# A change to a kernel

A Trainium2 kernel in raw Bass for eight cores. Each change is traced through the code before it is run; then its result is given, and at the end why.

## The inputs

The reference program's inputs, by name, type and shape, before any split over the cores:

~~~text
L0_attn_x: float32 [4, 1024, 256]
L0_attn_Wq: float32 [256, 256]
L0_attn_bq: float32 [256]
L0_attn_Wk: float32 [256, 256]
L0_attn_bk: float32 [256]
L0_attn_Wv: float32 [256, 256]
L0_attn_bv: float32 [256]
L0_attn_W1: float32 [256, 256]
L0_attn_b1: float32 [256]
L0_attn_W2: float32 [1024, 256]
L0_attn_b2: float32 [1024]
L0_attn_W3: float32 [256, 1024]
L0_attn_b3: float32 [256]
L0_ffn_Wq: float32 [256, 256]
L0_ffn_Wk: float32 [256, 256]
L0_ffn_Wv: float32 [256, 256]
L0_ffn_Wo: float32 [256, 256]
L0_ffn_g1: float32 [256]
L0_ffn_b1: float32 [256]
L0_ffn_g2: float32 [256]
L0_ffn_b2: float32 [256]
L0_ffn_Wg: float32 [256, 8]
L0_ffn_W1: float32 [8, 256, 128]
L0_ffn_W2: float32 [8, 128, 256]
~~~

## The kernel

This version passes the check below. Parts that the changes do not touch are left out, as marked.

~~~python
import math
from contextlib import ExitStack
import concourse.bass as bass
from concourse import mybir
ACT = mybir.ActivationFunctionType
ALU = mybir.AluOpType
AX = mybir.AxisListType
F32 = mybir.dt.float32
F32R = mybir.dt.float32r
BF16 = mybir.dt.bfloat16
U32 = mybir.dt.uint32
CORES = 8
P = 128
NB, S, D = 4, 1024, 256
HID = 1024
NH, DK = 16, 16
NE, EH = 8, 128
T = S // P
K = D // P
HALF = 512
C = S // HALF
TH = T // C
# ... lines 23 to 32 stand in the diff
class LayerNorm:
    def __init__(self, sb, nc, name, mhalf, groups, once=None, twice=0):
        tiles, self.groups, self.mhalf = groups[-1].stop, groups, mhalf
        self.columns = [[0] * (g < (len(groups) if once is None else once)) + [1] * (g < twice)
# ... lines 37 to 45 left out
    def tile_stats(self, dve, t, src):
        dve.bn_stats(self.stats[:, t, :], src).then_inc(self.stats_done, 1)
    def moments(self, dve, g):
# ... lines 49 to 54 left out
        for u in self.columns[g]:
            scale, add = ((1.0, LN_EPS), (1.0 + LN_EPS, LN_EPS * LN_EPS))[u]
            dve.tensor_scalar(self.spread[:, tiles, u], self.mean_var[:, tiles, 1], scale, add, ALU.mult, ALU.add)\
                .then_inc(self.spread_done, 1)
    def roots(self, pool, g):
        some, columns = self.groups[g], self.columns[g]
        tiles, factors = slice(some.start, some.stop), slice(columns[0], columns[-1] + 1)
        pool.wait_ge(self.spread_done, sum(len(c) for c in self.columns[:g + 1]))
# ... lines 63 to 67 left out
    def normalise(self, dve, t, dst, src, factor=0):
# ... lines 69 to 74 left out
def build(nc, a, out):
    with ExitStack() as ctx:
# ... lines 77 to 79 left out
        def region(*layers):
            held, buffers = [], []
            for layer in layers:
                held.append(sum(math.prod(shape[1:]) * size[dt] for _, shape, dt in layer))
            for layer in layers[:-1]:
                with ExitStack() as layer_ctx:
                    buffers += [layer_ctx.enter_context(nc.sbuf_tensor(*buffer)) for buffer in layer]
            buffers += [sb(*buffer) for buffer in layers[-1]]
            if held[-1] < max(held):
                sb(f"{layers[-1][0][0]}_room", [P, (max(held) - held[-1]) // 4])
            return buffers
        def weight_pair(name, shape):
            hi = sb(f"{name}_hi", shape, F32R)
            lo, raw = region([(f"{name}_lo", shape, F32R)], [(f"{name}_raw", shape, F32)])
            return (hi, lo), raw
        def flat(buffer):
            return buffer[:, :, :].rearrange("p a b -> p (a b)")
        def semaphore(name):
            return nc.alloc_semaphore(name)
        ident = sb("ident", [P, P])
        mhalf = sb("minus_half", [P, 2 * T])
# ... lines 101 to 109 stand in the diff
        w2, w3 = (w2_hi, w2_lo), (w3_hi, w3_lo)
        x_in = sb("x_in", [P, T, D])
        a_rows = x_in
        m_rows = x_in[:, 0:TH, :]
        y_rows = x_in[:, TH:T, :]
        tok = sb("tok", [P, T, D])
        qk, *u2 = region([("qk", [P, T, 2 * D], F32)], [(f"u2_{n}", [P, NE, D], F32R) for n in ("hi", "lo")])
        xn = qk[:, T // 2:T, :].rearrange("p t (u d) -> p (t u) d", u=2)
# ... lines 118 to 129 stand in the diff
        oT = [sb(f"oT_{n}", [P, K, HALF], F32R) for n in ("hi", "lo")]
        xfT = oT
        *h1T, rest32, vh, o_out = region([(f"h1T_{n}", [P, K, HALF], F32R) for n in ("hi", "lo")],
                                         [("rest32", [P, K, HALF], F32), ("vh", [P, 2, T, VW], F32),
                                          ("o_out", [P, 2, QUARTER], F32)])
        xf32 = rest32
        f32 = sb("f32", [P, 2, HALF])
        v32 = f32[:, :, :].rearrange("p n (u d) -> p n u d", u=2)
        bias_rows = sb("bias_rows", [P, TH, D])
        bqk_row, bv_row = flat(bias_rows)[:, 0:2 * D], bias_rows[:, 2:4, :]
        z = bias_rows
        b3_row = sb("b3_row", [P, D])
# ... lines 142 to 148 stand in the diff
        rnorm = sb("rnorm", [P, T, 2])
        rden = sb("rden", [P, T])
        inv_sum = sb("inv_sum", [P, 2, TH])
        banks = ctx.enter_context(nc.psum_tensor("banks", [P, 8, HALF], F32))
        X, Y = 0, 4
        maxima = sb("maxima", [P, 2, TH])
        wg = sb("wg", [P, K, NE])
        col = {n: sb(f"norm_{n}", [P, K]) for n in ("g1", "b1", "g2", "b2")}
        lane = sb("lane", [P, TH, NE])
# ... lines 158 to 165 left out
        picked = sb("picked", [P, 2, TH, NE])
        weighted = sb("weighted", [P, 2, TH, NE])
        cw = sb("cw", [P, TH, NE])
# ... lines 169 to 176 stand in the diff
        loaded = {n: semaphore(f"{n}_loaded") for n in weights}
        turn = {n: i for i, n in enumerate(weights)}
        hi_cut, first_cut, later_cut = (semaphore(f"weights_{n}") for n in ("hi_cut", "first_cut", "later_cut"))
        def load_weights(sp, n):
            sp.dma_start(weights[n][2][:, :, :], a[n].rearrange("(k p) n -> p k n", p=P))\
                .then_inc(loaded[n], 16)
        def cut_weights_hi(act, n):
            hi, lo, raw = weights[n]
            act.wait_ge(loaded[n], 16)
            act.activation(hi[:, :, :], raw[:, :, :], ACT.Copy).then_inc(hi_cut, 1)
        def cut_weights_lo(eng, n):
            hi, lo, raw = weights[n]
            eng.wait_ge(hi_cut, turn[n] + 1)
            eng.tensor_tensor(lo[:, :, :], raw[:, :, :], hi[:, :, :].bitcast(F32), ALU.subtract)\
                .then_inc(later_cut if turn[n] else first_cut, 1)
        def wait_weights(pe, n):
            if turn[n] == 0:
                pe.wait_ge(first_cut, 1)
            else:
                pe.wait_ge(later_cut, turn[n])
# ... lines 197 to 208 left out
        xT_ready, xT_hi, xT_lo = (semaphore(f"xT_{n}") for n in ("ready", "hi", "lo"))
# ... lines 210 to 214 left out
        qkT_ready, qkT_hi, qkT_lo = (semaphore(f"qkT_{n}") for n in ("ready", "hi", "lo"))
# ... lines 216 to 218 left out
        oT_ready, oT_hi, oT_lo = (semaphore(f"oT_{n}") for n in ("ready", "hi", "lo"))
        h3_ready, h3_biased, h3_normed = semaphore("h3_ready"), semaphore("h3_biased"), semaphore("h3_normed")
# ... lines 221 to 228 stand in the diff
        k_loaded = [semaphore(f"k_loaded{n}") for n in range(SLOTS)]
        shift_loaded = [semaphore(f"shift_loaded{n}") for n in range(SLOTS)]
        max_ready, max_read = semaphore("max_ready"), semaphore("max_read")
# ... lines 232 to 238 stand in the diff
        xfT_ready, xf_done, xf_hi, xf_lo = (semaphore(f"xf_{n}") for n in ("ready", "done", "hi", "lo"))
        gate_ready, choose, gap_exp_done = semaphore("gate_ready"), semaphore("choose"), semaphore("gap_exp_done")
# ... lines 241 to 251 left out
        def bank_of(n):
            if n < 2 * T:
                return X + n % 4
            for c in range(C):
# ... lines 256 to 258 left out
        AX_BANK = (X, Y + 2)
        UNITS = ((1, 0, 0, 2), (1, 1, 0, 3), (0, 0, 0, 0), (0, 1, 0, 1), (1, 0, 1, 2), (1, 1, 1, 3))
# ... lines 261 to 276 stand in the diff
        @block.sync
# ... lines 278 to 299 stand in the diff
            for dst, src in ((bqk_row[:, 0:D], a["bq"]), (bqk_row[:, D:2 * D], a["bk"]), (bv_row[:, 0, :], a["bv"]),
                             (bv_row[:, 1, :], a["bv"])):
                sp.dma_start(dst, src.to_broadcast([P, D])).then_inc(consts, 16)
            load_weights(sp, "WvT")
            sp.dma_start(b3_row[:, :], a["b3"].to_broadcast([P, D])).then_inc(consts, 16)
            for dst, src in ((b1_col, "b1"), (b2_col, "b2"), *((col[n], f"f{n}") for n in col)):
                sp.dma_start(dst[:, :], a[src]).then_inc(consts, 16)
            sp.dma_start(wg[:, :, :], a["Ug"].rearrange("(k p) n -> p k n", p=P)).then_inc(consts, 16)
            for n in ("W1T", "W2T", "W3T"):
                load_weights(sp, n)
            sp.wait_ge(v_ready, T // 2)
            for n in ("Uqk", "Uv", "U1"):
                load_weights(sp, n)
            sp.wait_ge(qkT_ready, 4 * K)
            load_weights(sp, "U2")
            sp.wait_ge(tile_ready, CUT_H1[1] + K)
# ... lines 316 to 342 stand in the diff
            sp.wait_ge(out_stored, 16 * TH)
        @block.gpsimd
        def _(pool):
            pool.memset(mhalf[:, :], -0.5).then_inc(ident_zeroed, 1)
            pool.memset(ident[:, :], 0.0).then_inc(ident_zeroed, 1)
            pool.wait_ge(ident_zeroed, 2)
            pool.affine_select(out=ident[:, :], in_=ident[:, :], compare_op=ALU.not_equal, fill=1.0, base=0,
# ... lines 350 to 355 left out
            pool.iota(lane[:, :, :], [[0, TH], [1, NE]], base=0, channel_multiplier=0,
                      allow_small_or_imprecise_dtypes=True).then_inc(prepared, 1)
# ... lines 358 to 363 left out
            for n in range(T // 4, T // 2):
                two = slice(2 * n, 2 * n + 2)
                pool.wait_ge(v_hi, n + 1)
                pool.tensor_tensor(v[1][:, two, 0:D], v32[:, n % 2, :, :], v[0][:, two, 0:D].bitcast(F32),
                                   ALU.subtract).then_inc(v_lo_rest, 1)
# ... lines 369 to 371 left out
                ln_out.roots(pool, g)
            for g in range(len(own_pairs)):
# ... lines 374 to 399 stand in the diff
            pool.memset(spread32[:, :, :], 0.0).then_inc(spread_set, 1)
            for n in range(2):
                pool.wait_ge(spread_set, n + 1)
                pool.affine_select(out=spread32[:, :, :], in_=spread32[:, :, :], compare_op=ALU.not_equal, fill=1.0,
                                   base=-NE * n, pattern=[[-1, NE], [0, P]], channel_multiplier=1)\
# ... lines 405 to 416 left out
        def _(act):
            def cut_hi(n, hi):
                act.wait_ge(f32_done, n + 1)
                act.activation(hi, f32[:, n % 2, :], ACT.Copy).then_inc(hi_done, 1)
            def make(n, bank, func, **kw):
# ... lines 422 to 425 left out
                act.activation(f32[:, n % 2, :], banks[:, bank, :], func, **kw).then_inc(f32_done, 1)
# ... lines 427 to 432 left out
            def values_hi(n):
                act.wait_ge(v_biased, n + 1)
                act.activation(v[0][:, 2 * n:2 * n + 2, 0:D], v32[:, n % 2, :, :], ACT.Copy).then_inc(v_hi, 1)
            def qk_transposed_hi(tiles):
                for n in tiles:
                    which, c, k = 1 - n // (C * K), n // K % 2, n % K
                    act.wait_ge(qkT_ready, n + 1)
                    act.activation((qT, kT)[which][0][:, k, HALF * c:HALF * c + HALF], banks[:, Y + n % 4, :],
                                   ACT.Copy).then_inc(qkT_hi, 1)
# ... lines 442 to 451 left out
            def o_transposed_hi(c):
                for k in range(K):
                    act.wait_ge(oT_ready, K * c + k + 1)
                    act.activation(oT[0][:, k, :], banks[:, Y + k, :], ACT.Copy).then_inc(oT_hi, 1)
# ... lines 456 to 501 left out
            def attention_input(c):
                for k in range(K):
                    n = CUT_A + K * c + k
# ... lines 505 to 518 stand in the diff
                               banks[:, AV_BANK[n], :].rearrange("p (u d) -> p u d", u=2), ACT.Copy)\
# ... lines 520 to 556 stand in the diff
            attention_hi(1)
            for k in range(K):
                act.wait_ge(xfT_ready, k + 1)
                act.activation(xf32[:, k, :], banks[:, k, :], ACT.Identity, bias=col["b2"][:, k:k + 1],
                               scale=col["g2"][:, k:k + 1]).then_inc(xf_done, 1)
            for k in range(K):
                act.wait_ge(xf_done, k + 1)
                act.activation(xfT[0][:, k, :], xf32[:, k, :], ACT.Copy).then_inc(xf_hi, 1)
            def lift(e):
                act.wait_ge(up_ready, e + 1)
                act.activation(lifted[:, e, :], banks[:, WIDE_BANK + e % 4, :], ACT.Relu).then_inc(up_lifted, 1)
            act.wait_ge(choose, 6)
            act.activation(gap_exp[:, :], gap[:, :], ACT.Exp).then_inc(gap_exp_done, 1)
            act.wait_ge(choose, 19)
            act.activation(cw_pair[:, :, 0:NE], cw[:, :, :], ACT.Copy).then_inc(cw_hi, 1)
            for n in range(NE + 4):
                if n < NE:
                    lift(n)
                if n >= 4:
                    act.wait_ge(up_weighed, n - 3)
                    act.activation(hidden[0][:, n - 4, :], lifted[:, n - 4, :], ACT.Copy).then_inc(up_hi, 1)
        @block.vector
        def _(dve):
            def cut_lo(n, hi, lo):
                dve.wait_ge(hi_done, n + 1)
                dve.tensor_tensor(lo, f32[:, n % 2, :], hi.bitcast(F32), ALU.subtract).then_inc(lo_done, 1)
# ... lines 583 to 585 left out
            def attention_rows(c):
                for t in halves[c]:
                    bank = banks[:, (Y, X)[c] + t % 4, :]
                    dve.wait_ge(o_ready, t + 1)
                    dve.reciprocal(rden[:, t:t + 1], bank[:, D:D + 1]).then_inc(den_inverted, 1)
# ... lines 591 to 593 left out
            def o_transposed_lo(c):
                for k in range(K):
                    dve.wait_ge(oT_hi, K * c + k + 1)
                    dve.tensor_tensor(oT[1][:, k, :], banks[:, Y + k, :], oT[0][:, k, :].bitcast(F32),
                                      ALU.subtract).then_inc(oT_lo, 1)
# ... lines 599 to 604 left out
            def values_lo(n):
                two = slice(2 * n, 2 * n + 2)
                dve.wait_ge(v_hi, n + 1)
                dve.tensor_tensor(v[1][:, two, 0:D], v32[:, n % 2, :, :], v[0][:, two, 0:D].bitcast(F32),
                                  ALU.subtract).then_inc(v_lo, 1)
# ... lines 610 to 614 left out
            def qk_transposed_lo(n):
                which, c, k = 1 - n // (C * K), n // K % 2, n % K
# ... lines 617 to 619 left out
                dve.tensor_tensor(dst[1][:, k, half], banks[:, Y + n % 4, :], dst[0][:, k, half].bitcast(F32),
                                  ALU.subtract).then_inc(qkT_lo, 1)
# ... lines 622 to 643 left out
            def attention_input_lo(c):
                for k in range(K):
                    half = slice(HALF * c, HALF * c + HALF)
# ... lines 647 to 657 stand in the diff
                for t in pairs[g]:
                    ln_in.tile_stats(dve, t, x_in[:, t, :])
# ... lines 660 to 664 left out
            def x_transposed_lo(c):
                half = slice(HALF * c, HALF * c + HALF)
                for k in range(K):
                    dve.wait_ge(xT_hi, K * c + k + 1)
                    dve.tensor_tensor(xT[1][:, k, half], banks[:, X + K * c + k, :], xT[0][:, k, half].bitcast(F32),
                                      ALU.subtract).then_inc(xT_lo, 1)
# ... lines 671 to 738 left out
            attention_input_lo(1)
            unit_rest(4)
# ... lines 741 to 790 stand in the diff
            dve.wait_ge(z_done, TH)
            for g, some in enumerate(own_pairs):
# ... lines 793 to 807 left out
            def after(step):
                dve.wait_ge(choose, step)
            def step(instruction):
# ... lines 811 to 841 left out
            dve.tensor_copy(cwT[:, :], banks[0:2 * NE, CWT_BANK, :]).then_inc(cwT_copied, 1)
# ... lines 843 to 846 left out
            for e in range(NE):
                dve.wait_ge(up_lifted, e + 1)
                dve.wait_ge(cw_spread, e + 1)
                dve.tensor_tensor(lifted[:, e, :], lifted[:, e, :], banks[:, CW_BANK[e % 3], :], ALU.mult).then_inc(up_weighed, 1)
# ... lines 851 to 870 left out
        def _(pe):
# ... lines 872 to 880 left out
            def transpose_qk(tiles):
                for n in tiles:
                    which, c, k = 1 - n // (C * K), n // K % 2, n % K
# ... lines 884 to 893 left out
            def scores(c, tiles):
                for kt in tiles:
# ... lines 896 to 900 left out
                    if kt == 0:
                        pe.wait_ge(qkT_lo, C * K + K * (c + 1))
# ... lines 903 to 906 left out
            def attend(c):
                for t in halves[c]:
                    bank, q = banks[:, (Y, X)[c] + t % 4, 0:D + 2], t % TH
# ... lines 910 to 956 left out
            def mlp_out(c, tiles):
                wait_weights(pe, "W3T")
                for t in tiles:
                    bank, q = banks[:, (X, Y)[c] + t % 4, 0:D], t % TH
# ... lines 961 to 1013 left out
            transpose_o(1)
            mlp_out(0, (0, 1))
# ... lines 1016 to 1022 stand in the diff
            def attention_input(c):
                for q in range(TH):
                    t = TH * c + q
                    if c == 1 and q >= 2:
                        fill(Y, FILL_ROWS[q - 2])
# ... lines 1028 to 1035 left out
            def project_unit(n):
                which, m, c, bank = UNITS[n]
                pe.wait_ge(lo_done, CUT_A + K * (c + 1))
                if n >= EARLY_UNITS:
                    pe.wait_ge(rest_done, n - EARLY_UNITS + 1)
                first = D * which + P * m
# ... lines 1042 to 1045 left out
            def project_values(n):
                if AV_BANK[n] >= Y:
                    pe.wait_ge(h3_biased, TH + n + 1)
                else:
                    pe.wait_ge(rest_done, n + 1)
# ... lines 1051 to 1062 left out
            for n in range(EARLY_UNITS):
                project_unit(n)
            attention_input(1)
            project_values(0)
            project_values(1)
            project_unit(4)
# ... lines 1069 to 1155 stand in the diff
            pe.wait_ge(exp_done, NH * T)
            pe.wait_ge(aoT_lo, K)
# ... lines 1158 to 1162 left out
            fill(GATE_BANK, 8)
# ... lines 1164 to 1211 left out
            pe.wait_ge(up_lifted, NE)
# ... lines 1213 to 1248 left out
    for core in range(CORES):
# ... lines 1250 to 1254 left out
~~~

## The check

Each version is built for the chip and then run in the instruction-level simulator with its race detector on. The run must end, and the outputs must be finite and agree with the reference within bounds. A version can fail by a data race, a semaphore race, a deadlock, NaN or inf, wrong values, a read of memory that it has not written, or a refusal by the build. The simulator fills memory that was never written with NaN and refuses most reads of bytes that still belong to an earlier tile. The race detector takes semaphore waits and drains, with what follows from them, as order. Queue order serves between TensorE's matmuls and transposes, except in the row-tile case below; on another engine it does not order a compute instruction's write after an earlier compute instruction's read, whatever the distance. It also counts as data races, when nothing orders them, two engines on one PSUM bank and 32-partition quadrant, reads included; two matmuls from different row tiles of one tiling mode into one bank and quadrant; and two Pool instructions in which different Q7 cores both read or both write the same 16 partitions, the cores being counted from each operand's start partition. A wait on an engine's compute instruction covers its earlier compute instructions. Most reads of SBUF or PSUM bytes last written under another tensor's name are refused, padding included.

## Change 1, to the kernel above

~~~diff
--- before.py
+++ after.py
@@ -23,10 +23,11 @@
 M2 = HID // P
 LN_EPS = 1e-5
 NORM_FLOOR = 1e-24
-PARTS = 3
-NPOS = 6
+PARTS = 2
+NPOS = 3
 STACK = NPOS * DK
 SHIFT_ROWS = 2
+ROWS = 64
 SLOTS = 4
 VW = 32
 QUARTER = HALF // 4
@@ -101,9 +102,9 @@
         (wqk, wqk_raw), (wv, wv_raw), (w1, w1_raw) = (weight_pair(n, [P, K, w])
                                                       for n, w in (("wqk", 2 * D), ("wv", D), ("w1", D)))
         uqk, uv, uo = wqk, wv, w1
-        w2_hi, k_stack = region([("w2_hi", [P, K, HID], F32R)], [("k_stack", [P, SLOTS, S], BF16)])
+        w2_hi, k_stack = region([("w2_hi", [P, K, HID], F32R)], [("k_stack", [P, SLOTS, HALF], F32R)])
         w2_lo, w2_raw, q_stack = region([("w2_lo", [P, K, HID], F32R)], [("w2_raw", [P, K, HID], F32)],
-                                        [("q_stack", [P, SLOTS, HALF], BF16)])
+                                        [("q_stack", [P, SLOTS, HALF], F32R)])
         w3_hi, o_rows = region([("w3_hi", [P, M2, D], F32R)], [("o_rows", [P, TH, D], F32)])
         w3_lo, w3_raw, *aoT = region([("w3_lo", [P, M2, D], F32R)], [("w3_raw", [P, M2, D], F32)],
                                      [("aoT_hi", [P, K, HALF], F32R), ("aoT_lo", [P, K, HALF], F32R)])
@@ -118,12 +119,12 @@
         u2_raw = xn
         (xT, u1_raw) = weight_pair("xT", [P, K, S])
         u1 = xT
-        *qT, k_parts, lifted = region([(f"qT_{n}", [P, K, S], F32R) for n in ("hi", "lo")],
-                                      [("k_parts", [P, K * PARTS, S], BF16)], [("lifted", [P, NE, HALF], F32)])
+        *qT, k_pair, lifted = region([(f"qT_{n}", [P, K, S], F32R) for n in ("hi", "lo")],
+                                      [("k_pair", [P, C * K * PARTS, HALF], F32R)], [("lifted", [P, NE, HALF], F32)])
         kT = [sb(f"kT_{n}", [P, K, S], F32R) for n in ("hi", "lo")]
         axT = kT
-        *v, rows_v, q_parts = region([(f"v_{n}", [P, T, D + 2], F32R) for n in ("hi", "lo")],
-                                     [("rows_v", [P, T, D], F32), ("q_parts", [P, K * PARTS, HALF], BF16)])
+        *v, rows_v, q_pair = region([(f"v_{n}", [P, T, D + 2], F32R) for n in ("hi", "lo")],
+                                     [("rows_v", [P, T, D], F32), ("q_pair", [P, K * PARTS, HALF], F32R)])
         *wide, probs = region([(f"wide_{n}", [P, M2, HALF], F32R) for n in ("hi", "lo")],
                               [("probs", [P, 2 * T, HALF], F32)])
         hidden = wide
@@ -142,7 +143,7 @@
         b1_col = sb("b1_col", [P, K])
         b2_col = sb("b2_col", [P, M2])
         squares = sb("squares", [P, 2, D])
-        neg_hi, neg_lo = (flat(squares)[0:TH, n * P:(n + 1) * P].bitcast(BF16)
+        neg_hi, neg_lo = (flat(squares)[0:TH, n * 2 * P:(n + 1) * 2 * P].bitcast(F32R)
                           .rearrange("r (u p) -> r u p", u=2) for n in range(2))
         ssq = sb("ssq", [P, T, 2])
         ssq_floor = sb("ssq_floor", [P, T, 2])
@@ -169,8 +170,8 @@
         cw_pair = sb("cw_pair", [P, TH, 2 * NE], F32R)
         cwT = flat(uv[0])[0:2 * NE, 0:HALF]
         spread32, spread = (flat(w)[0:2 * NE, :].rearrange("r (e p) -> r e p", e=NE) for w in (wqk_raw, uqk[1]))
-        q_dram = nc.dram_tensor("q_rows", [D, NPOS, HALF], BF16).ap()
-        k_dram = nc.dram_tensor("k_rows", [D, NPOS, S], BF16).ap()
+        q_dram = nc.dram_tensor("q_rows", [D, NPOS, HALF], F32).ap()
+        k_dram = [nc.dram_tensor(f"k_rows{c}", [D, NPOS, HALF], F32).ap() for c in range(C)]
         weights = {"WqkT": (*wqk, wqk_raw), "WvT": (*wv, wv_raw), "W1T": (*w1, w1_raw), "W2T": (*w2, w2_raw),
                    "W3T": (*w3, w3_raw), "Uqk": (*uqk, wqk_raw), "Uv": (*uv, wv_raw), "U1": (*u1, u1_raw),
                    "U2": (*u2, u2_raw), "Uo": (*uo, w1_raw)}
@@ -221,8 +222,7 @@
         x1_done = semaphore("x1_done")
         prepared, spread_set = semaphore("buffers_prepared"), semaphore("spread_set")
         a_normed, z_done = semaphore("a_normed"), semaphore("z_done")
-        part1_done, rest_done = semaphore("part1_done"), semaphore("rest_done")
-        part2_done, part3_done = semaphore("part2_done"), semaphore("part3_done")
+        unit_hi, rest_done = semaphore("unit_hi"), semaphore("rest_done")
         unit_ready = semaphore("unit_ready")
         av_ready, av_copied, vh_ready = semaphore("av_ready"), semaphore("av_copied"), semaphore("vh_ready")
         q_loaded = [semaphore(f"q_loaded{n}") for n in range(SLOTS)]
@@ -232,7 +232,7 @@
         neg_hi_done = semaphore("neg_hi_done")
         st_ready, exp_done, pv_done = semaphore("st_ready"), semaphore("exp_done"), semaphore("pv_done")
         o_copied = semaphore("o_copied")
-        o_turned, inv_done, o_divided = semaphore("o_turned"), semaphore("inv_done"), semaphore("o_divided")
+        inv_done = semaphore("inv_done")
         aoT_ready = semaphore("aoT_ready")
         aoT_hi, aoT_lo = semaphore("aoT_hi"), semaphore("aoT_lo")
         wo_ready, x2_done, m_normed = semaphore("wo_ready"), semaphore("x2_done"), semaphore("m_normed")
@@ -261,16 +261,36 @@
         EARLY_UNITS = 4
         AV_BANK = (4, 5, 0, 1)
         unit_stored = [semaphore(f"unit_stored{n}") for n in range(len(UNITS))]
-        def unit_parts(n):
+        def unit_pair(n):
             which, m, c, _ = UNITS[n]
-            return (q_parts, k_parts)[which][:, PARTS * m:PARTS * m + PARTS, HALF * c:HALF * c + HALF]
-        ST, PV, LAG = 4, 6, 3
+            first = PARTS * (K * c + m)
+            return (q_pair, k_pair)[which][:, first:first + PARTS, :]
+        ST, ST_BANKS, PV = 4, 3, 7
         WIDE_BANK, CW_BANK, GATE_BANK, CWT_BANK = 2, (0, 1, 6), 6, 7
-        HEAD0 = 2 * TH + 1
-        def step_base(j):
-            return HEAD0 + (TH + 1) * j
-        def transposed_step(j):
-            return TH + 1 if j == 0 else step_base(j - 1) + (2 if j - 1 < NH - 2 else 1)
+        def max_bank_turns():
+            yield from (("tile", 0, q) for q in range(TH))
+            yield from (("tile", 1, 0), ("maxima", 0), ("tile", 1, 1), ("tile", 1, 2))
+            for j in range(NH):
+                if j + 1 < NH:
+                    yield "tile", j + 1, TH - 1
+                if j + 2 < NH:
+                    yield "tile", j + 2, 0
+                if j + 1 < NH:
+                    yield "maxima", j + 1
+                if j + 2 < NH:
+                    yield "tile", j + 2, 1
+                if j > 0:
+                    yield "head", j - 1
+                if j + 2 < NH:
+                    yield "tile", j + 2, 2
+            yield "head", NH - 1
+        STEP = {turn: n + 1 for n, turn in enumerate(max_bank_turns())}
+        def max_bank(step):
+            return 2 * ((step - 1) % 2)
+        def key_tile(s):
+            return s // 2 + TH * (s % 2)
+        def group_rows(g, many):
+            return slice(ROWS * g, ROWS * g + many)
         xb = a["x"].rearrange("(t p) d -> p t d", p=P)
         outb = out.rearrange("(t p) d -> p t d", p=P)
         block = ctx.enter_context(nc.Block())
@@ -278,22 +298,29 @@
         def _(sp):
             def store_unit(n):
                 which, m, c, _ = UNITS[n]
-                own = unit_parts(n)
-                sources = ((own, own[:, 0:2, :], own[:, 0:1, :]) if which else
-                           (own[:, 0:1, :].to_broadcast([P, 3, HALF]), own[:, 1:2, :].to_broadcast([P, 2, HALF]),
-                            own[:, 2:3, :]))
-                sp.wait_ge(part3_done, n + 1)
-                for first, many, src in zip((0, 3, 5), (3, 2, 1), sources):
-                    sp.dma_start((q_dram, k_dram)[which][P * m:P * m + P, first:first + many,
-                                                         HALF * c:HALF * c + HALF], src).then_inc(unit_stored[n], 16)
-            def load_stack(stack, rows, sems, j):
-                sp.dma_start(stack[0:STACK, j % SLOTS, :], rows[DK * j:DK * j + DK, :, :]
-                             .rearrange("r a s -> (r a) s")).then_inc(sems[j % SLOTS], 16)
+                own, rows = unit_pair(n).bitcast(F32), slice(P * m, P * m + P)
+                sp.wait_ge(rest_done, n + 1)
+                if which:
+                    sp.dma_start(k_dram[c][rows, 0:2, :], own).then_inc(unit_stored[n], 16)
+                    sp.dma_start(k_dram[c][rows, 2, :], own[:, 0, :]).then_inc(unit_stored[n], 16)
+                else:
+                    sp.dma_start(q_dram[rows, 0:2, :], own[:, 0:1, :].to_broadcast([P, 2, HALF]))\
+                        .then_inc(unit_stored[n], 16)
+                    sp.dma_start(q_dram[rows, 2, :], own[:, 1, :]).then_inc(unit_stored[n], 16)
+            def load_keys(j, c):
+                sp.dma_start(k_stack[group_rows(c, STACK), j % SLOTS, :].bitcast(F32), k_dram[c][DK * j:DK * j + DK, :, :]
+                             .rearrange("r a s -> (r a) s")).then_inc(k_loaded[j % SLOTS], 16)
+            def load_queries(j):
+                for g in range(2):
+                    sp.dma_start(q_stack[group_rows(g, STACK), j % SLOTS, :].bitcast(F32), q_dram[DK * j:DK * j + DK, :, :]
+                                 .rearrange("r a s -> (r a) s")).then_inc(q_loaded[j % SLOTS], 16)
             def load_shift(j):
-                sp.wait_ge(max_read, transposed_step(j))
-                for row, src in ((STACK, neg_hi), (STACK + 1, neg_lo)):
-                    sp.dma_start(q_stack[row:row + 1, j % SLOTS, :].rearrange("o (t p) -> o t p", p=P),
-                                 src[:, j % 2, :]).then_inc(shift_loaded[j % SLOTS], 16)
+                sp.wait_ge(max_read, STEP["maxima", j])
+                for g in range(2):
+                    for n, src in enumerate((neg_hi, neg_lo)):
+                        row = ROWS * g + STACK + n
+                        sp.dma_start(q_stack[row:row + 1, j % SLOTS, :].bitcast(F32)
+                                     .rearrange("o (t p) -> o t p", p=P), src[:, j % 2, :].bitcast(F32)).then_inc(shift_loaded[j % SLOTS], 16)
             for g, two in enumerate(pairs):
                 sp.dma_start(x_in[:, two.start:two.stop, :], xb[:, two.start:two.stop, :]).then_inc(x_loaded[g], 16)
             load_weights(sp, "WqkT")
@@ -316,27 +343,31 @@
             load_weights(sp, "Uo")
             for n in range(EARLY_UNITS):
                 store_unit(n)
-            sp.wait_ge(unit_stored[2], 3 * 16)
             sp.wait_ge(tile_ready, CUT_A)
+            sp.wait_ge(unit_stored[2], 2 * 16)
             for j in range(SLOTS):
-                load_stack(q_stack, q_dram, q_loaded, j)
+                load_queries(j)
             store_unit(4)
-            for n in (0, 4):
-                sp.wait_ge(unit_stored[n], 3 * 16)
+            sp.wait_ge(prepared, 3)
+            sp.wait_ge(unit_stored[0], 2 * 16)
             for j in range(SLOTS):
-                load_stack(k_stack, k_dram, k_loaded, j)
+                load_keys(j, 0)
+            sp.wait_ge(unit_stored[4], 2 * 16)
+            for j in range(SLOTS):
+                load_keys(j, 1)
                 if j == 1:
                     store_unit(5)
             for n in (1, 3, 5):
-                sp.wait_ge(unit_stored[n], 3 * 16)
+                sp.wait_ge(unit_stored[n], 2 * 16)
             load_shift(0)
             for j in range(NH):
                 if j + 1 < NH:
                     load_shift(j + 1)
                 if j + SLOTS < NH:
                     sp.wait_ge(st_ready, T * (j + 1))
-                    load_stack(q_stack, q_dram, q_loaded, j + SLOTS)
-                    load_stack(k_stack, k_dram, k_loaded, j + SLOTS)
+                    load_queries(j + SLOTS)
+                    for c in range(C):
+                        load_keys(j + SLOTS, c)
             for t in range(TH):
                 sp.wait_ge(out_done, t + 1)
                 sp.dma_start(outb[:, t, :], y_rows[:, t, :]).then_inc(out_stored, 16)
@@ -374,26 +405,20 @@
                 ln_z.roots(pool, g)
             pool.wait_ge(tile_ready, CUT_A)
             ln_z.wait_roots(pool, len(own_pairs) - 1)
-            pool.memset(k_stack[STACK:STACK + SHIFT_ROWS, :, :], 1.0).then_inc(prepared, 1)
-            pool.wait_ge(prepared, 2)
+            for g in range(2):
+                pool.memset(k_stack[ROWS * g + 32:ROWS * g + ROWS, :, :].bitcast(F32), 1.0).then_inc(prepared, 1)
+            pool.wait_ge(prepared, 3)
             pool.memset(vh[:, :, :, :], 1.0).then_inc(prepared, 1)
             for g in range(len(own_pairs), PAIRS):
                 ln_out.roots(pool, g)
                 ln_z.roots(pool, g)
-            def third_part(n):
-                own = unit_parts(n)
-                pool.wait_ge(part2_done, n + 1)
-                pool.tensor_tensor(own[:, 2, :], rest32[:, n % 2, :], own[:, 1, :], ALU.subtract)\
-                    .then_inc(part3_done, 1)
-            for n in range(len(UNITS)):
-                third_part(n)
             cut_weights_lo(pool, "Uo")
             def head_values(j):
                 if j >= 2:
                     pool.wait_ge(pv_done, 4 * (j - 1))
                 pool.tensor_copy(vh[:, j % 2, :, 0:DK], rows_v[:, :, DK * j:DK * j + DK]).then_inc(vh_ready, 1)
             pool.wait_ge(av_copied, T // 2)
-            pool.wait_ge(prepared, 3)
+            pool.wait_ge(prepared, 4)
             for j in range(NH):
                 head_values(j)
             pool.wait_ge(vh_ready, NH)
@@ -505,14 +530,11 @@
                     act.wait_ge(tile_ready, n + 1)
                     make(n, AX_BANK[c] + k, ACT.Identity, bias=col["b1"][:, k:k + 1], scale=col["g1"][:, k:k + 1])
                     cut_hi(n, axT[0][:, k, HALF * c:HALF * c + HALF])
-            def first_part(n):
+            def unit_first(n):
                 which, m, c, bank = UNITS[n]
                 act.wait_ge(unit_ready, n + 1)
-                act.activation(unit_parts(n)[:, 0, :], banks[:, bank, :], ACT.Copy,
-                               scale=1.0 if which else DK ** -0.5).then_inc(part1_done, 1)
-            def second_part(n):
-                act.wait_ge(rest_done, n + 1)
-                act.activation(unit_parts(n)[:, 1, :], rest32[:, n % 2, :], ACT.Copy).then_inc(part2_done, 1)
+                act.activation(unit_pair(n)[:, 0, :], banks[:, bank, :], ACT.Copy,
+                               scale=1.0 if which else DK ** -0.5).then_inc(unit_hi, 1)
             def values_copied(n):
                 act.wait_ge(av_ready, n + 1)
                 act.activation(rows_v[:, 2 * n:2 * n + 2, :],
@@ -520,37 +542,33 @@
                     .then_inc(av_copied, 1)
             attention_input(0)
             for n in range(EARLY_UNITS):
-                first_part(n)
-                if n > 0:
-                    second_part(n - 1)
+                unit_first(n)
             attention_input(1)
-            second_part(EARLY_UNITS - 1)
             values_copied(0)
             values_copied(1)
             for n in range(EARLY_UNITS, len(UNITS)):
-                first_part(n)
-                second_part(n)
+                unit_first(n)
             values_copied(2)
             values_copied(3)
             cut_weights_hi(act, "Uo")
-            def exponential(j, kt):
-                n = T * j + kt
+            def exponential(j, s):
+                n = T * j + s
                 act.wait_ge(st_ready, n + 1)
                 if j >= 2:
-                    act.wait_ge(pv_done, 4 * (j - 2) + kt // 2 + 1)
-                act.activation(probs[:, n % (2 * T), :], banks[:, ST + n % 2, :], ACT.Exp).then_inc(exp_done, 1)
+                    act.wait_ge(pv_done, 4 * (j - 2) + s // 2 + 1)
+                act.activation(probs[:, n % (2 * T), :], banks[:, ST + n % ST_BANKS, :], ACT.Exp).then_inc(exp_done, 1)
             def copy_o(j):
                 act.wait_ge(pv_done, 4 * (j + 1))
                 if j >= 2:
-                    act.wait_ge(o_turned, j - 1)
-                act.activation(o_out[:, j % 2, :], banks[:, PV + j % 2, 0:QUARTER], ACT.Copy).then_inc(o_copied, 1)
+                    act.wait_ge(max_ready, STEP["head", j - 2])
+                act.activation(o_out[:, j % 2, :], banks[:, PV, 0:QUARTER], ACT.Copy).then_inc(o_copied, 1)
             def attention_hi(k):
                 act.wait_ge(aoT_ready, k + 1)
                 act.activation(aoT[0][:, k, :], banks[:, k, :], ACT.Copy).then_inc(aoT_hi, 1)
             for j in range(NH):
-                for kt in range(T):
-                    exponential(j, kt)
-                    if kt == LAG and j > 0:
+                for s in range(T):
+                    exponential(j, s)
+                    if s == 3 and j > 0:
                         copy_o(j - 1)
             copy_o(NH - 1)
             attention_hi(0)
@@ -647,11 +665,10 @@
                     cut_lo(CUT_A + K * c + k, axT[0][:, k, half], axT[1][:, k, half])
             def unit_rest(n):
                 which, m, c, bank = UNITS[n]
-                dve.wait_ge(part1_done, n + 1)
-                if n >= 2:
-                    dve.wait_ge(part3_done, n - 1)
-                dve.scalar_tensor_tensor(out=rest32[:, n % 2, :], in0=banks[:, bank, :],
-                                         scalar=1.0 if which else DK ** -0.5, in1=unit_parts(n)[:, 0, :],
+                dve.wait_ge(unit_hi, n + 1)
+                own = unit_pair(n)
+                dve.scalar_tensor_tensor(out=own[:, 1, :], in0=banks[:, bank, :],
+                                         scalar=1.0 if which else DK ** -0.5, in1=own[:, 0, :].bitcast(F32),
                                          op0=ALU.mult, op1=ALU.subtract).then_inc(rest_done, 1)
             def input_moments(g):
                 dve.wait_ge(x_loaded[g], 16)
@@ -741,50 +758,54 @@
             unit_rest(5)
             for t in range(TH):
                 ln_z.normalise(dve, t, z[:, t, :], tok[:, t, :]).then_inc(z_done, 1)
-            def tile_maximum(j, q, step):
+            def tile_maximum(j, q):
+                step = STEP["tile", j, q]
                 dve.wait_ge(max_ready, step)
-                dve.tensor_reduce(maxima[:, j % 2, q:q + 1], banks[:, 2 * ((step - 1) % 2):2 * ((step - 1) % 2) + 2, :],
+                dve.tensor_reduce(maxima[:, j % 2, q:q + 1], banks[:, max_bank(step):max_bank(step) + 2, :],
                                   AX.XY, ALU.max).then_inc(max_read, 1)
             def negated_maxima(j):
-                step = transposed_step(j)
-                turned = banks[0:TH, 2 * ((step - 1) % 2), 0:P]
+                step = STEP["maxima", j]
+                turned = banks[0:TH, max_bank(step), 0:P]
                 dve.wait_ge(max_ready, step)
                 if j >= 2:
-                    dve.wait_ge(shift_loaded[(j - 2) % SLOTS], 32 * ((j - 2) // SLOTS + 1))
+                    dve.wait_ge(shift_loaded[(j - 2) % SLOTS], 64 * ((j - 2) // SLOTS + 1))
                 dve.tensor_scalar(neg_hi[:, j % 2, :], turned, -1.0, None, ALU.mult).then_inc(neg_hi_done, 1)
                 dve.wait_ge(neg_hi_done, j + 1)
-                dve.scalar_tensor_tensor(out=neg_lo[:, j % 2, :], in0=turned, scalar=-1.0, in1=neg_hi[:, j % 2, :],
-                                         op0=ALU.mult, op1=ALU.subtract).then_inc(max_read, 1)
+                dve.scalar_tensor_tensor(out=neg_lo[:, j % 2, :], in0=turned, scalar=-1.0,
+                                         in1=neg_hi[:, j % 2, :].bitcast(F32), op0=ALU.mult, op1=ALU.subtract)\
+                    .then_inc(max_read, 1)
             def divide_head(j):
-                turned = banks[:, PV + j % 2, QUARTER:QUARTER + P].rearrange("p (u r) -> p u r", u=TH)
-                dve.wait_ge(o_turned, j + 1)
+                step = STEP["head", j]
+                turned = banks[:, max_bank(step), 0:P].rearrange("p (u r) -> p u r", u=TH)
+                dve.wait_ge(max_ready, step)
                 dve.reciprocal(inv_sum[:, j % 2, :], turned[:, :, DK]).then_inc(inv_done, 1)
                 dve.wait_ge(inv_done, j + 1)
                 dve.tensor_tensor(o_rows[:, :, DK * j:DK * j + DK], turned[:, :, 0:DK],
                                   inv_sum[:, j % 2, :].unsqueeze(2).to_broadcast([P, TH, DK]), ALU.mult)\
-                    .then_inc(o_divided, 1)
+                    .then_inc(max_read, 1)
             def attention_lo(k):
                 dve.wait_ge(aoT_hi, k + 1)
                 dve.tensor_tensor(aoT[1][:, k, :], banks[:, k, :], aoT[0][:, k, :].bitcast(F32), ALU.subtract)\
                     .then_inc(aoT_lo, 1)
             for q in range(TH):
-                tile_maximum(0, q, q + 1)
+                tile_maximum(0, q)
+            tile_maximum(1, 0)
             negated_maxima(0)
-            for q in range(TH):
-                tile_maximum(1, q, TH + 1 + q + 1)
+            tile_maximum(1, 1)
+            tile_maximum(1, 2)
             for j in range(NH):
-                base, more = step_base(j), j + 2 < NH
-                if more:
-                    tile_maximum(j + 2, 0, base + 1)
+                if j + 1 < NH:
+                    tile_maximum(j + 1, TH - 1)
+                if j + 2 < NH:
+                    tile_maximum(j + 2, 0)
                 if j + 1 < NH:
                     negated_maxima(j + 1)
-                if more:
-                    for q in range(1, TH - 1):
-                        tile_maximum(j + 2, q, base + 2 + q)
+                if j + 2 < NH:
+                    tile_maximum(j + 2, 1)
                 if j > 0:
                     divide_head(j - 1)
-                if more:
-                    tile_maximum(j + 2, TH - 1, base + 1 + TH)
+                if j + 2 < NH:
+                    tile_maximum(j + 2, 2)
             attention_lo(0)
             divide_head(NH - 1)
             attention_lo(1)
@@ -1016,7 +1037,7 @@
             hidden_1(1)
             mlp_out(0, (2, 3))
             hidden_2(1)
-            FILL_ROWS, FILL_LOADS, FILL_MAXIMA = (8, 3), 38, 3
+            FILL_ROWS, FILL_LOADS, FILL_MAXIMA = (8, 3), 30, 3
             def fill(bank, many):
                 for _ in range(many):
                     pe.matmul(banks[:, bank, :], uqk[0][:, 0, 0:P], uqk[0][:, 1, :], start=True, stop=True)
@@ -1069,87 +1090,94 @@
             project_unit(5)
             project_values(2)
             project_values(3)
-            def max_tile(j, q, step):
-                slot = j % SLOTS
+            def max_tile(j, q):
+                step, slot = STEP["tile", j, q], j % SLOTS
                 if q == 0:
-                    pe.wait_ge(q_loaded[slot], 16 * (j // SLOTS + 1))
-                    pe.wait_ge(k_loaded[slot], 16 * (j // SLOTS + 1))
+                    pe.wait_ge(q_loaded[slot], 32 * (j // SLOTS + 1))
+                    pe.wait_ge(k_loaded[slot], 32 * (j // SLOTS + 1))
                 if step <= 2:
                     pe.wait_ge((av_copied, rest_done)[step - 1], (T // 2, len(UNITS))[step - 1])
                 else:
                     pe.wait_ge(max_read, step - 2)
-                for c in range(C):
-                    mm = pe.matmul(banks[:, 2 * ((step - 1) % 2) + c, :], q_stack[0:STACK, slot, P * q:P * q + P],
-                                   k_stack[0:STACK, slot, HALF * c:HALF * c + HALF], start=True, stop=True)
+                for g in range(2):
+                    rows = group_rows(g, STACK)
+                    mm = pe.matmul(banks[:, max_bank(step) + g, :], q_stack[rows, slot, P * q:P * q + P],
+                                   k_stack[rows, slot, :], start=True, stop=True)
                 mm.then_inc(max_ready, 1)
-            def transpose_maxima(j, need):
-                step = transposed_step(j)
-                pe.wait_ge(max_read, need)
-                pe.transpose(banks[0:TH, 2 * ((step - 1) % 2), 0:P], maxima[:, j % 2, :], ident[:, :])\
+            def transpose_maxima(j):
+                step = STEP["maxima", j]
+                pe.wait_ge(max_read, STEP["tile", j, TH - 1])
+                pe.wait_ge(max_read, step - 2)
+                pe.transpose(banks[0:TH, max_bank(step), 0:P], maxima[:, j % 2, :], ident[:, :])\
                     .then_inc(max_ready, 1)
-            def transposed_scores(j, kt):
-                n, slot, rows = T * j + kt, j % SLOTS, STACK + SHIFT_ROWS
-                if kt == 0:
-                    pe.wait_ge(shift_loaded[slot], 32 * (j // SLOTS + 1))
-                if n >= 2:
-                    pe.wait_ge(exp_done, n - 1)
-                pe.matmul(banks[:, ST + n % 2, :], k_stack[0:rows, slot, P * kt:P * kt + P], q_stack[0:rows, slot, :],
+            def transposed_scores(j, s):
+                n, slot, rows, column = T * j + s, j % SLOTS, group_rows(s % 2, STACK + SHIFT_ROWS), P * (s // 2)
+                if s == 0:
+                    pe.wait_ge(shift_loaded[slot], 64 * (j // SLOTS + 1))
+                if n >= ST_BANKS:
+                    pe.wait_ge(exp_done, n - ST_BANKS + 1)
+                pe.matmul(banks[:, ST + n % ST_BANKS, :], k_stack[rows, slot, column:column + P], q_stack[rows, slot, :],
                           start=True, stop=True).then_inc(st_ready, 1)
-            def weigh_values(j, kt):
-                pe.wait_ge(exp_done, T * j + kt + 1)
-                if kt == 0:
+            def weigh_values(j, s):
+                pe.wait_ge(exp_done, T * j + s + 1)
+                if s == 0:
                     pe.wait_ge(vh_ready, j + 1)
-                    if j >= 2:
-                        pe.wait_ge(o_divided, j - 1)
+                    if j > 0:
+                        pe.wait_ge(o_copied, j)
                 for u in range(4):
-                    mm = pe.matmul(banks[VW * u:VW * u + VW, PV + j % 2, 0:QUARTER], vh[:, j % 2, kt, :],
-                                   probs[:, (T * j + kt) % (2 * T), QUARTER * u:QUARTER * u + QUARTER],
-                                   start=kt == 0, stop=kt == T - 1)
-                if kt % 2 == 1:
+                    mm = pe.matmul(banks[VW * u:VW * u + VW, PV, 0:QUARTER], vh[:, j % 2, key_tile(s), :],
+                                   probs[:, (T * j + s) % (2 * T), QUARTER * u:QUARTER * u + QUARTER],
+                                   start=s == 0, stop=s == T - 1)
+                if s % 2 == 1:
                     mm.then_inc(pv_done, 1)
             def transpose_head(j):
+                step = STEP["head", j]
                 pe.wait_ge(o_copied, j + 1)
-                pe.transpose(banks[:, PV + j % 2, QUARTER:QUARTER + P], o_out[:, j % 2, :], ident[:, :])\
-                    .then_inc(o_turned, 1)
+                pe.wait_ge(max_read, step - 2)
+                pe.transpose(banks[:, max_bank(step), 0:P], o_out[:, j % 2, :], ident[:, :]).then_inc(max_ready, 1)
             def transpose_o_rows(k):
                 for u in range(TH):
                     mm = pe.transpose(banks[:, k, P * u:P * u + P], o_rows[:, u, P * k:P * k + P], ident[:, :])
                 mm.then_inc(aoT_ready, 1)
-            fill(PV + 1, FILL_LOADS)
+            fill(PV, FILL_LOADS)
             for q in range(TH):
-                max_tile(0, q, q + 1)
-                fill(PV + 1, FILL_MAXIMA)
-            transpose_maxima(0, TH)
-            for q in range(TH):
-                max_tile(1, q, TH + 1 + q + 1)
-                fill(PV + 1, FILL_MAXIMA)
-            pe.wait_ge(prepared, 3)
+                max_tile(0, q)
+                fill(PV, FILL_MAXIMA)
+            max_tile(1, 0)
+            transpose_maxima(0)
+            fill(PV, FILL_MAXIMA)
+            for q in (1, 2):
+                max_tile(1, q)
+                fill(PV, FILL_MAXIMA)
+            pe.wait_ge(prepared, 4)
             for j in range(NH):
-                base, more = step_base(j), j + 2 < NH
-                for kt in range(T):
-                    transposed_scores(j, kt)
-                    if more and kt == 0:
-                        max_tile(j + 2, 0, base + 1)
-                    if j + 1 < NH and kt == 1:
-                        transpose_maxima(j + 1, base)
-                    if more and kt >= 2 and kt % 2 == 0:
-                        max_tile(j + 2, kt // 2, base + 2 + kt // 2)
-                    if kt >= LAG:
-                        weigh_values(j, kt - LAG)
-                    elif j > 0:
-                        weigh_values(j - 1, T + kt - LAG)
-                    if kt == T - 3 and j > 0:
+                for i in range(T // 2):
+                    transposed_scores(j, 2 * i)
+                    transposed_scores(j, 2 * i + 1)
+                    if i == 0 and j + 1 < NH:
+                        max_tile(j + 1, TH - 1)
+                    if i == 1 and j + 2 < NH:
+                        max_tile(j + 2, 0)
+                    if i == 1 and j + 1 < NH:
+                        transpose_maxima(j + 1)
+                    if i == 2 and j + 2 < NH:
+                        max_tile(j + 2, 1)
+                    if i == 3 and j > 0:
                         transpose_head(j - 1)
-                    if kt == T - 1 and j == NH - 1:
-                        pe.wait_ge(max_read, transposed_step(NH - 1))
-                        pe.wait_ge(o_divided, NH // K)
-                        transpose_o_rows(0)
-            for kt in range(T - LAG, T):
-                weigh_values(NH - 1, kt)
+                    if i == 3 and j + 2 < NH:
+                        max_tile(j + 2, 2)
+                    for s in (2 * i - 4, 2 * i - 3):
+                        if s >= 0:
+                            weigh_values(j, s)
+                        elif j > 0:
+                            weigh_values(j - 1, T + s)
+            for s in range(T - 4, T):
+                weigh_values(NH - 1, s)
+            pe.wait_ge(max_read, STEP["head", NH - 2])
+            transpose_o_rows(0)
             transpose_head(NH - 1)
-            pe.wait_ge(o_divided, NH - 1)
             fill(GATE_BANK, 4)
-            pe.wait_ge(o_divided, NH)
+            pe.wait_ge(max_read, STEP["head", NH - 1])
             transpose_o_rows(1)
             fill(GATE_BANK, 6)
             wait_weights(pe, "Uo")
~~~

### Trace

1. Hunks in order.
- Constants: PARTS 3→2, NPOS 6→3, so STACK = 48; ROWS = 64 is new.
- Buffers: k_stack and q_stack become [P,4,512] F32R; k_pair [P,8,512] and q_pair [P,4,512] replace the bf16 parts; neg_hi/neg_lo become F32R over all 512 columns of squares; the DRAM rows become F32, keys split by c.
- Semaphores: unit_hi replaces part1/2/3_done; o_turned and o_divided go.
- Banks: ST = 4..6, PV = 7; STEP numbers the uses of banks 0..3 by max tiles, maxima and heads.
- SP: two stores per unit, two key loads, two query loads and four shift loads per head.
- Pool: two k_stack memsets; third_part goes.
- ACT, DVE and PE: units take unit_hi and rest_done; maxima, heads and loops follow STEP. FILL_LOADS 38→30.

2. Space. k_stack is 4·512·4 = 8192 bytes and w2_hi is 2·1024·4 = 8192. q_stack equals w2_raw at 8192. k_pair is 8·2048 = 16384, as are the qT pair and lifted. rows_v 8192 + q_pair 8192 = 16384, against v at 2·8·258·4 = 16512. No region grows.

3. Unit indices. `first = PARTS * (K * c + m)`: queries (c=0) use 0 and 2; keys use 0, 2, 4, 6, ending at 8. ACT writes [:,0], DVE waits `unit_hi, n + 1`, reads [:,0] and one PSUM operand, and writes [:,1]; legal, one PSUM input. SP waits `rest_done, n + 1`, which carries ACT's write too. Rows are q = hi,hi,lo and k = hi,lo,hi, giving hh + hl + lh: the right product.

4. Are DRAM rows stored before they are loaded? Heads 0..3 use rows 0..63, so m=0. Queries wait unit_stored[2] ≥ 32 (two DMAs). Keys c=0 wait unit 0, keys c=1 wait unit 4. Heads from 8 need m=1: units 1, 3, 5 are waited at 32 before load_shift(0). Unit 5's store in the j==1 trip needs only rest_done 6, which depends on no stack load.

5. Does the matmul read unwritten stack rows? Scores read 0:50 and 64:114. The memsets write 32:64 and 96:128, legal quadrant starts with no partition in common. Loads write 0:48 and 64:112. Overlap 32:48 needs order: iota brings prepared to 1, the memsets to 3, and SP has `sp.wait_ge(prepared, 3)` before load_keys. Rows 48, 49, 112, 113 keep 1.0. q_stack's same rows come from the four shift DMAs. PE waits prepared 4 before the scores, the vh memset being the fourth.

6. DMA counts. k_loaded and q_loaded each gain 32 per head, and PE waits 32·(j//4+1). shift_loaded gains 64, waited as 64. Refill of head j+4 follows `st_ready, T * (j + 1)`, after head j's last score; max_tile(j,3) was issued in trip j−1. The shift for j+4 needs STEP["maxima", j+4], later still. No wait can be met by a later head's increments.

7. STEP against the streams. tile(0,0..3)=1..4, tile(1,0)=5, maxima 0=6, tile(1,1)=7, tile(1,2)=8. j=0: 9, 10, maxima 1=11, 12, 13. j=1: tile(2,3)=14, 15, maxima 2=16, 17, head 0=18, tile(3,2)=19. PE issues tile(j+1,3) at i=0; tile(j+2,0) then maxima at i=1; tile(j+2,1) at i=2; head then tile(j+2,2) at i=3: the same order. DVE's loop matches. Last ones: tile(15,3)=92, maxima 15=93, head 13=94, head 14=95, head 15=96.

8. Banks 0..3. Every user waits max_read ≥ step−2, except steps 1 and 2, which wait av_copied 4 (banks 0, 1) and rest_done 6 (banks 2, 3). transpose_maxima(15) additionally needs 92 = step−1, which DVE reaches alone. Bank parity alternates, so DVE never reads a bank being written.

9. Is maxima overwritten early? tile(2,0) writes slot 0 after max_ready 10; the transpose of head 0 was step 6. For squares, negated_maxima(2) waits shift_loaded[0] ≥ 64. inv_sum[j%2] is rewritten only after max_ready for head j, whose transpose waited far past head j−2's max_read. All ordered by semaphore.

10. Row tiles. max_tile puts g=0 and g=1 in different banks. Scores n and n+3 share a bank with opposite parity, hence different row tiles: n=3 goes to bank 4 and waits exp_done 1; n=64 waits 62, exactly exponential 61; n=127 waits 125. Neighbouring scores use different banks. The PSUM page's row-tile hazard is thus held off by waits. The increment on g=1 only is sound, since the TensorE page gives matmuls in-order completion.

11. Bank 7. weigh_values(j,0) waits o_copied j. Could this lock? Trip j, i=1 issues scores(j,3) and then weighs (j−1,6),(j−1,7); ACT runs exponential(j,3), then copy_o(j−1) on pv_done 4j. PE reaches weigh(j,0) at i=2. For j−1 ≥ 2 the copy also waits head j−3, issued in trip j−2. No cycle. transpose_head(j−1) at i=3 needs o_copied j, already due. The four column tiles write separate quadrants.

12. New ST bank 6 at n=2: AX_BANK[1] reads ended before lo_done, waited in project_unit(4). Banks 4, 5 were read before av_copied 4. At the end fill(GATE_BANK, 4) hits bank 6 after weigh_values(15,7) waited all exponentials.

13. Key order. Score s reads rows s%2 and column s//2, so key tile s//2 + 4·(s%2); `key_tile(s)` is the vh index. The maximum over two banks covers both halves. Sums and values agree.

14. Tail. Head 14 lies in bank 0; transpose_o_rows(0) waits 95. Head 15 lies in bank 2 (step 96), transposed after o_copied 16. transpose_o_rows(1) writes bank 1 after 96. attention_lo(0) precedes divide_head(15) on DVE but needs only aoT_hi 1, after copy_o(15) on ACT; no cycle.

15. Removed third_part: rest32's first use is now xf32, written by ACT before reading. Pool's Uo cut still waits hi_cut. No printed line still names a removed semaphore.

16. Operand legality. Both stacks are written as `bitcast(F32)` by DMA and memset, then read as F32R by matmul. DMA without a cast is legal on SP. Whether the build demands an F32R-typed producer, the Trainium skill does not say; hi and lo values were already written as F32R and 1.0 is exact, so values are safe. How the ones columns of v are written is left out. This stays the one open risk.

17. Weighing. No race, cycle or missing write follows from the printed lines. The riskiest new access is the score bank shared by different row tiles, closed by `pe.wait_ge(exp_done, n - ST_BANKS + 1)`. A refusal over F32R producers is possible but unsupported. The forecast is a pass.

Verdict before the run: it passes the check (chance of passing: 77 in 100).

### Result

The version passed the check. It also gave the right result on a Trainium2 chip.

## Why change 1 passed

A near version failed with a data race:

~~~text
PsumBankConflict: PSUM bank conflict (core 0): Activation READ(banks) and the earlier PE WRITE(banks) both use PSUM bank 7, partitions 0-31, and nothing orders them: the earlier instruction is PE instruction #1042 and engine Activation is only synchronized with PE instructions through #1034.
Prior Instruction I-3265 :  PE Matmult wait:S[exp_done]>=10 out=[dt.float32@banks_set+3712:[[4096, 32], [1, 128]]] in=[dt.float32@probs_set+4608:[[8192, 128], [1, 128]], dt.float32@vh_set+384:[[512, 128], [1, 32]]] start_tensor_calc=False stop_tensor_calc=False tile_size=(128, 32) tile_position=(0, 0) 
[cut]
~~~

From that version to this one (the hunks that bear on the fault; 11 others are left out):

~~~diff
--- before.py
+++ after.py
@@ -545,7 +561,6 @@
                 act.wait_ge(pv_done, 4 * (j + 1))
                 if j >= 2:
-                    act.wait_ge(o_turned, j - 1)
-                act.activation(o_out[:, j % 2, :], banks[:, PV, QUARTER * (j % 2):QUARTER * (j % 2) + QUARTER], ACT.Copy)\
-                    .then_inc(o_copied, 1)
+                    act.wait_ge(max_ready, STEP["head", j - 2])
+                act.activation(o_out[:, j % 2, :], banks[:, PV, 0:QUARTER], ACT.Copy).then_inc(o_copied, 1)
             def attention_hi(k):
                 act.wait_ge(aoT_ready, k + 1)
@@ -1108,9 +1123,8 @@
                 if s == 0:
                     pe.wait_ge(vh_ready, j + 1)
-                    if j >= 2:
-                        pe.wait_ge(o_copied, j - 1)
-                columns = slice(QUARTER * (j % 2), QUARTER * (j % 2) + QUARTER)
+                    if j > 0:
+                        pe.wait_ge(o_copied, j)
                 for u in range(4):
-                    mm = pe.matmul(banks[VW * u:VW * u + VW, PV, columns], vh[:, j % 2, key_tile(s), :],
+                    mm = pe.matmul(banks[VW * u:VW * u + VW, PV, 0:QUARTER], vh[:, j % 2, key_tile(s), :],
                                    probs[:, (T * j + s) % (2 * T), QUARTER * u:QUARTER * u + QUARTER],
                                    start=s == 0, stop=s == T - 1)
@@ -1118,9 +1132,8 @@
                     mm.then_inc(pv_done, 1)
             def transpose_head(j):
+                step = STEP["head", j]
                 pe.wait_ge(o_copied, j + 1)
-                if j >= 2:
-                    pe.wait_ge(o_divided, j - 1)
-                pe.transpose(banks[:, PV, TURNED + P * (j % 2):TURNED + P * (j % 2) + P], o_out[:, j % 2, :], ident[:, :])\
-                    .then_inc(o_turned, 1)
+                pe.wait_ge(max_read, step - 2)
+                pe.transpose(banks[:, max_bank(step), 0:P], o_out[:, j % 2, :], ident[:, :]).then_inc(max_ready, 1)
             def transpose_o_rows(k):
                 for u in range(TH):
~~~

The riskiest place is bank 7. With `PV = 7` for every head, ACT's `copy_o(j - 1)` reads the bank that PE next fills for head j. `copy_o` waits `pv_done, 4 * (j + 1)`, so head j's own writes are finished. In the other direction `weigh_values` waits, at s = 0, `if j > 0: pe.wait_ge(o_copied, j)`, so head j's first write follows the copy of head j−1.

The near version alternated only columns, `QUARTER * (j % 2)`, and waited `pe.wait_ge(o_copied, j - 1)` only from j = 2. Its message fits: `exp_done>=10` is 8·1 + 1 + 1, so head 1, s = 1; offset 3712 is 7·512 + 128, bank 7, second quarter; partitions 0-31 are u = 0. The ACT read is likely `copy_o(0)`, on columns 0 to 127. Disjoint columns do not help: the rule, in the message and on the Trainium skill's PSUM page, goes by bank and 32-partition quadrant, reads included.

The head transposes also left bank 7 for the banks ordered by `STEP`, where `pe.wait_ge(max_read, step - 2)` keeps PE off a bank that DVE still reads. In the near version `transpose_head` wrote bank 7 as well; no run shows a separate report for it.

The trace in hindsight. One detail is false: step 9 says that the transpose of head j waited far past head j−2's `max_read`, but for j = 15 it waits for 96 − 2 = 94, which is exactly head 13's step. The order still holds. Step 11 decided it: PE reaches `weigh_values(j, 0)` at i = 2, its wait on `o_copied` j holds bank 7, and ACT's copy needs only work issued by i = 1 or in earlier trips, so there is no cycle. Recounts agree: `STEP` runs to 96 (64 tiles, 16 maxima, 16 heads), head 14 at 95 in bank 0, head 15 at 96 in bank 2; score n = 64 waits 62. Step 16 left one doubt open, resting partly on left-out lines: whether the build accepts F32 writes by DMA and memset under F32R matmul reads. The pass settles it for this kernel, and the chip run gave the right result.

To carry over. When successive results of an accumulator share one PSUM bank and 32-partition quadrant and another engine copies each out in turn, check that the next result's first matmul waits for the other engine's copy of the previous one; separate columns of the bank do not replace that wait.
